# A change to a kernel

A Trainium2 kernel in raw Bass. Each change is traced through the code before it is run; then its result is given, and at the end why.

## The inputs

From the reference program:

~~~python
kernel_name = 'mk_rec_standalone_d1_rec_r8_1b6151'
~~~

The reference program's inputs, by name, type and shape:

~~~text
r_user_dense: float32 [1024, 25]
r_user_id: int32 [1024]
r_item_id: int32 [1024]
r_item_category: int32 [1024]
r_item_dur_bkt: int32 [1024]
r_item_dense: float32 [1024, 3]
r_history_seq: int32 [1024, 200]
L0_rec_user_W: float32 [25000, 64]
L0_rec_item_W: float32 [62500, 64]
L0_rec_cat_W: float32 [1000, 16]
L0_rec_dur_W: float32 [20, 8]
L0_rec_hist_W: float32 [62501, 64]
L0_rec_aW0: float32 [256, 64]
L0_rec_ab0: float32 [64]
L0_rec_aW1: float32 [64, 32]
L0_rec_ab1: float32 [32]
L0_rec_aW2: float32 [32, 1]
L0_rec_ab2: float32 [1]
L0_rec_mW0: float32 [244, 256]
L0_rec_mb0: float32 [256]
L0_rec_mW1: float32 [256, 128]
L0_rec_mb1: float32 [128]
L0_rec_mW2: float32 [128, 1]
L0_rec_mb2: float32 [1]
~~~

## The kernel

This version passes the check below. Parts that the changes do not touch are left out, as marked.

~~~python
from contextlib import ExitStack
import concourse.bass as bass
from concourse import mybir
ACT = mybir.ActivationFunctionType
ALU = mybir.AluOpType
AX = mybir.AxisListType
F32 = mybir.dt.float32
I32 = mybir.dt.int32
U32 = mybir.dt.uint32
def build_recommender(
    nc, user_dense, user_id, item_id, item_category, item_dur_bkt, item_dense, history_seq,
    user_W, item_W, cat_W, dur_W, hist_W, aW0, ab0, aW1, ab1, aW2, ab2,
    mW0, mb0, mW1, mb1, mW2, mb2, out,
):
    P = 128
    BATCH, HISTORY = history_seq.shape
    TILES = BATCH // P
    D = hist_W.shape[1]
    LAST = hist_W.shape[0] - 1
    LAST_KEY = float(-LAST)
    A0, A1 = aW0.shape[1], aW1.shape[1]
    UNIT = 8
    SLOTS = 2
    HALF = UNIT // 2
    N = HALF * P
    BLOCK = SLOTS * UNIT
    BLOCKS = -(-HISTORY // BLOCK)
    COLS = BLOCKS * BLOCK
# ... lines 29 to 35 stand in the diff
    X_ID = X_UD + UD
    X_POOL = X_ID + ID
    X_DIM = X_POOL + D
    X_IDS = X_DIM
    M0, M1 = mW0.shape[1], mW1.shape[1]
# ... lines 41 to 44 left out
    LAG = 2
    CAT_CHUNKS = -(-cat_W.shape[0] // P)
    CHUNKS = CAT_CHUNKS + 1
    MASKED = -1000000000.0
    def per_row(ap):
        if len(ap.shape) == 1:
            return ap.rearrange("(p t) -> p t", t=TILES)
        return ap.rearrange("(p t) n -> p t n", t=TILES)
    ctx = ExitStack()
    with ctx:
        def sb(name, shape, dt=F32):
            return ctx.enter_context(nc.sbuf_tensor(name, shape, dt))
        def bank(name):
            return ctx.enter_context(nc.psum_tensor(name, [P, N], F32))
        def sem(name):
            return ctx.enter_context(nc.semaphore(name))
        def slot_sems(name):
            return [sem(f"{name}_{s}") for s in range(SLOTS)]
        ids = sb("ids", [P, 4, TILES], I32)
        ids_f = sb("ids_f", [P, 4, TILES])
# ... lines 65 to 84 stand in the diff
        wa = sb("wa", [D, A0])
        wb = sb("wb", [D, A0])
        wd = sb("wd", [D, A0])
# ... lines 88 to 101 left out
        last_row = sb("last_row", [P, D])
        item_term = sb("item_term", [2 * A0, TILES * P])
        feat = sb("feat", [P, SLOTS, UNIT, 2 * D])
# ... lines 105 to 110 left out
        hist = sb("hist", [P, 2, COLS, D])
# ... lines 112 to 117 left out
        last_exp = sb("last_exp", [P, HISTORY])
        last_exp_sum = sb("last_exp_sum", [P, 1])
        own_exp = sb("own_exp", [P, COLS])
# ... lines 121 to 128 stand in the diff
        row_numbers = sb("row_numbers", [P, CAT_CHUNKS])
# ... lines 130 to 134 left out
        m0 = sb("m0", [P, M0 // P, P])
        m1 = sb("m1", [M1, P])
# ... lines 137 to 144 stand in the diff
        p_misc, p_misc2 = bank("p_misc"), bank("p_misc2")
        p_xT = [p_misc[:, 0:P], p_misc[:, P:2 * P]]
# ... lines 147 to 152 stand in the diff
        mlp_loaded = sem("mlp_loaded")
        weights_cleared = sem("weights_cleared")
# ... lines 155 to 166 stand in the diff
        cleared = sem("cleared")
# ... lines 168 to 171 left out
        last_feat = sem("last_feat")
# ... lines 173 to 180 left out
        last_l2 = sem("last_l2")
# ... lines 182 to 187 stand in the diff
        hist_kept = slot_sems("hist_kept")
        transposed_lo = slot_sems("transposed_lo")
        transposed_hi = slot_sems("transposed_hi")
        copied_lo = slot_sems("copied_lo")
        copied_hi = slot_sems("copied_hi")
# ... lines 193 to 201 left out
        dve_passed = sem("dve_passed")
        block_sorted = sem("block_sorted")
        pool_step = sem("pool_step")
        tile_step = sem("tile_step")
# ... lines 206 to 208 left out
        x_taken = sem("x_taken")
        diagonals_ready = sem("diagonals_ready")
        x_transposed = sem("x_transposed")
# ... lines 212 to 219 left out
        m2_summed = sem("m2_summed")
# ... lines 221 to 226 stand in the diff
            return (columns + (BLOCK - 1)) >> 4
        block_registers = {}
        def block_at(eng, group, n):
# ... lines 230 to 243 stand in the diff
                (cd_rows[:, 0:full, 0:C_DIM], cat_W[0:full * P, :].rearrange("(c p) n -> p c n", p=P)),
                (cd_rows[0:cat_W.shape[0] - full * P, full, 0:C_DIM], cat_W[full * P:, :]),
                (cd_rows[0:dur_W.shape[0], CAT_CHUNKS, C_DIM:CD], dur_W),
                (mw0_lo[:, :], mW0[0:P, :]), (mw0_hi[0:X_HI, :], mW0[P + CD:, :]), (mw0_hi[CD_AT:X_K, :], mW0[P:P + CD, :]),
                (mw1[:, :, :], mW1.rearrange("(c p) n -> p c n", p=P)), (mw2[:, :], mW2),
# ... lines 249 to 263 stand in the diff
            nc.gpsimd.memset(w2[:, :], 0.0).then_inc(weights_cleared, 1)
            nc.gpsimd.memset(identity[:, :], 0.0).then_inc(identity_step, 1)
            pool.wait_ge(identity_step, 1)
            nc.gpsimd.affine_select(out=identity[:, :], in_=identity[:, :], compare_op=ALU.not_equal, fill=1.0,
                                    base=0, pattern=[[-1, P]], channel_multiplier=1).then_inc(identity_step, 1)
# ... lines 269 to 304 stand in the diff
                            x_taken, xT_copied, m0_ready, m1_ready, z_ready):
                act.sem_inc(counted, 1)
# ... lines 307 to 354 left out
            def exponentials(t):
                act.wait_ge(max_ready, t + 1)
# ... lines 357 to 363 stand in the diff
                act.wait_ge(transposed_hi[s], g + 1)
                nc.scalar.activation(featT[:, s, N:2 * N], p_hi[:, :], ACT.Copy).then_inc(copied_hi[s], 1)
# ... lines 366 to 371 left out
                else:
                    put_scores(0, g, (t & 1) * COLS + v * BLOCK)
                    act.reg_mov(late_at, act.snap((t & 1) * COLS + v * BLOCK + UNIT))
            def take_x(t):
# ... lines 376 to 382 stand in the diff
                    ins = nc.scalar.activation(ids_diagonal[:, n, :], identity[:, :], ACT.Copy,
                                               scale=x_now[:, X_IDS + n:X_IDS + n + 1])
# ... lines 385 to 436 left out
            act.wait_ge(z_ready, TILES + LAG + 1)
            nc.scalar.activation(z, z, ACT.Exp, scale=-1.0, bias=neg_mbias2[:, :]).then_inc(exp_z, 1)
        @block.tensor
        def _(pe):
            for counted in (*transposed_lo, *transposed_hi, *layer0_done, *layer1_done, *layer2_done,
# ... lines 442 to 456 stand in the diff
            for c in range(2):
                nc.tensor.matmul(p_h0[c][:, :], w_item[:, :], itemT[:, c * N:(c + 1) * N],
                                 start=True, stop=True).then_inc(item_term_summed, 1)
            pe.wait_ge(last_feat, 2)
            for c, dst in enumerate((p_lo, p_hi)):
                for k in range(HALF):
                    last = nc.tensor.transpose(dst[:, k * P:(k + 1) * P], last_unit[:, c * HALF + k, :], identity[:, :])
# ... lines 464 to 494 left out
            def pe_unit(g, s):
# ... lines 496 to 501 left out
                for k in range(HALF):
                    last = nc.tensor.transpose(p_hi[:, k * P:(k + 1) * P], feat[:, s, HALF + k, :], identity[:, :])
# ... lines 504 to 511 left out
                layer2(1 - s, g)
# ... lines 513 to 518 stand in the diff
                for n in range(2):
                    last = nc.tensor.matmul(p_ids[:, n * P:(n + 1) * P], ones[:, :], ids_diagonal[:, n, :],
                                            start=True, stop=True)
                last.then_inc(x_transposed, 1)
            def sum_cd(t):
                pe.wait_ge(z_ready, t + 1)
                pe.wait_ge(one_hot_ready, t + 2)
                for c in range(CHUNKS):
                    last = nc.tensor.matmul(p_cd, cd_rows[:, c, :], one_hot[:, c, :], start=(c == 0), stop=(c == CHUNKS - 1))
# ... lines 528 to 571 left out
        def _(dve):
            for counted in (*index_ready, *product_ready, *copied_lo, *item_added, block_sorted, history_pooled):
                dve.sem_inc(counted, 1)
            dve.sem_inc(sort_step, 4)
            dve.sem_inc(one_hot_ready, 1)
            dve.sem_inc(pool_step, 3)
            for never_written, value in ((ones, 1.0), (masked, MASKED), (own_exp, 0.0), (pooled, 0.0), (scores, 0.0),
# ... lines 579 to 600 stand in the diff
            dve.wait_ge(keys_step, 3)
            nc.vector.tensor_tensor(wrapped[:, :, :], wrapped[:, :, :], history[:, :, :], ALU.add).then_inc(keys_step, 1)
            dve.wait_ge(keys_step, 4)
# ... lines 604 to 606 left out
            nc.vector.scalar_tensor_tensor(out=keys[:, 0:TILES, :], in0=history[:, :, :], scalar=0.0,
                                           in1=wrapped[:, :, :], op0=ALU.is_equal, op1=ALU.subtract).then_inc(keys_step, 1)
            dve.wait_ge(keys_step, 6)
            for t in range(TILES):
# ... lines 611 to 618 stand in the diff
                    dve.wait_ge(sort_step, sorted_before * 4 + 2 * s)
                    dve.sem_inc(dve_passed, 1)
                    nc.vector.max(out=top[:, s, :], in_=unsorted[:, :]).then_inc(sort_step, 1)
# ... lines 622 to 625 left out
                columns = bass.ds(v * BLOCK, BLOCK)
# ... lines 627 to 633 left out
            def pool_block(t, v, pooled_before):
# ... lines 635 to 641 left out
                nc.vector.tensor_reduce(part[:, :], weighted[:, :, :].rearrange("p c d -> p d c"), op=ALU.add,
                                        axis=AX.X).then_inc(pool_step, 1)
                dve.wait_ge(pool_step, pooled_before * 3 + 2)
# ... lines 645 to 674 stand in the diff
                nc.vector.tensor_tensor(w_item[:, h * A0:(h + 1) * A0], wb[:, :], wd[:, :],
                                        ALU.subtract).then_inc(fold_step, 1)
            dve.wait_ge(items_transposed, 1)
            nc.vector.tensor_copy(itemT[:, 0:N], p_lo[0:D, :]).then_inc(itemT_copied, 1)
# ... lines 679 to 685 stand in the diff
            nc.vector.tensor_copy(featT[:, 1, 0:N], p_lo[:, :]).then_inc(last_copied_lo, 1)
            sort_block(0, GROUP - 1, GROUP)
            dve.wait_ge(last_l0, 1)
            for h in range(2):
# ... lines 690 to 695 stand in the diff
                    with dve.If(columns0 > v * BLOCK):
                        sort_block(0, v, v + 1)
            dve.wait_ge(last_l2, 1)
            nc.vector.tensor_scalar(last_score[:, :], p_score[:, 0:TILES], b2[:, :], None, ALU.add).then_inc(last_scored, 1)
            dve.wait_ge(last_scored, 1)
            block_registers[dve] = dve.alloc_register("dve_block")
            base = dve.alloc_register("dve_blocks")
            dve.reg_mov(base, 1)
# ... lines 704 to 709 stand in the diff
                nc.vector.tensor_scalar(padding[:, :].unsqueeze(1), tile_keys, 0.5, None, ALU.is_gt).then_inc(tile_step, 1)
                dve.wait_ge(tile_step, steps_before + 3)
                dve.sem_inc(dve_passed, 1)
                nc.vector.copy_predicated(tile_scores[:, :], padding[:, :], masked[:, :]).then_inc(tile_step, 1)
# ... lines 714 to 717 left out
                nc.vector.scalar_tensor_tensor(out=last_exp[:, :].unsqueeze(1), in0=tile_keys, scalar=LAST_KEY,
                                               in1=expd[:, :].unsqueeze(1), op0=ALU.is_le, op1=ALU.mult,
                                               accum_out=last_exp_sum[:, :]).then_inc(tile_step, 1)
                dve.wait_ge(tile_step, steps_before + 6)
                nc.vector.tensor_tensor(own_exp[:, 0:HISTORY], expd[:, :], last_exp[:, :], ALU.subtract).then_inc(tile_step, 1)
                nc.vector.tensor_scalar(pooled[:, :], last_row[:, :], last_exp_sum[:, :], None, ALU.mult).then_inc(tile_step, 1)
# ... lines 724 to 733 stand in the diff
                dve.wait_ge(transposed_lo[s], g + 1)
# ... lines 735 to 754 left out
            with dve.Fori(0, TILES) as t:
                columns_before, columns, columns_next, columns_most = (
                    dve.snap(register, min_val=0, max_val=HISTORY) for register in columns_at)
                before = dve.snap(base, min_val=1, max_val=(TILES - 1) * BLOCKS + 1)
# ... lines 759 to 766 stand in the diff
                dve.sem_inc(dve_passed, 1)
# ... lines 768 to 773 stand in the diff
                        if v == 0:
                            dve.wait_ge(scored[1], before + 1)
# ... lines 776 to 781 stand in the diff
                        columns_later = columns_of(dve, t + 3)
                        columns_most_later = dve.value_load(needed_most[0:1, bass.ds(t + 1, 1)], min_val=0, max_val=HISTORY)
# ... lines 784 to 813 left out
            columns = columns_of(dve, TILES)
            blocks_done = dve.snap(base, min_val=1, max_val=TILES * BLOCKS + 1)
            pooled_before = dve.snap(pooled_base, min_val=1, max_val=TILES * BLOCKS + 1)
# ... lines 817 to 822 stand in the diff
                    mark_ids(TILES)
            with dve.If(columns > LEAST):
                with dve.Fori(1, GROUPS) as group:
                    with dve.If(columns > group * (GROUP * BLOCK)):
                        with dve.Fori(0, GROUP) as n:
                            with dve.If(columns > (group * GROUP + n) * BLOCK):
# ... lines 829 to 839 stand in the diff
# ... lines 840 to 856 left out
~~~

## The check

Each version is built for the chip and then run in the instruction-level simulator with its race detector on. The run must end, and the outputs must be finite and agree with the reference within bounds. A version can fail by a data race, a semaphore race, a deadlock, NaN or inf, wrong values, a read of memory that it has not written, or a refusal by the build. The simulator fills memory that was never written with NaN and refuses most reads of bytes that still belong to an earlier tile.

## Change 1, to the kernel above

~~~diff
--- before.py
+++ after.py
@@ -29,7 +29,8 @@
     GROUP = 4
     GROUPS = -(-BLOCKS // GROUP)
     LEAST = GROUP * BLOCK
-    GATHERED = 16 * UNIT
+    STARTS = BLOCK // HALF + 1
+    DIGIT = 16
     C_DIM, DUR_DIM = cat_W.shape[1], dur_W.shape[1]
     UD, ID = user_dense.shape[1], item_dense.shape[1]
     X_UD = 2 * D
@@ -65,20 +66,31 @@
         ids_clamped = sb("ids_clamped", [P, 2, TILES], U32)
         history = sb("history", [P, TILES, HISTORY], I32)
         wrapped = sb("wrapped", [P, TILES, HISTORY])
-        keys = sb("keys", [P, TILES + 1, HISTORY])
+        keys = sb("keys", [P, TILES, HISTORY])
+        keys_next = sb("keys_next", [P, HISTORY])
         unsorted = sb("unsorted", [P, HISTORY])
         top = sb("top", [P, SLOTS, UNIT])
         keys_sorted = sb("keys_sorted", [P, TILES + 2, COLS])
         index_sorted = sb("index_sorted", [P, ((TILES + 1) * BLOCKS + 1) * BLOCK], U32)
         index_unit = sb("index_unit", [P, SLOTS, UNIT], U32)
         counts = sb("counts", [P, TILES])
+        numbers_i = sb("numbers_i", [P, 2, TILES], I32)
+        numbers = sb("numbers", [P, 2, TILES])
+        rank_by = sb("rank_by", [P, TILES])
+        beats = sb("beats", [P, TILES, TILES])
+        rank = sb("rank", [P, TILES])
+        row_of = sb("row_of", [P, TILES + LAG + 2, TILES])
+        ids_picked = sb("ids_picked", [P, 4, TILES])
+        counts_picked = sb("counts_picked", [P, TILES])
+        half_starts_i = sb("half_starts_i", [1, STARTS], I32)
+        half_starts = sb("half_starts", [1, STARTS])
+        passing = sb("passing", [1, STARTS, TILES])
+        passing_tiles = sb("passing_tiles", [1, STARTS])
+        digits = sb("digits", [1, STARTS])
+        packed_f = sb("packed_f", [1, 1])
+        packed = sb("packed", [1, 1], I32)
         counts_max = sb("counts_max", [TILES, 1])
         needed = sb("needed", [1, TILES + 3], I32)
-        block_starts_i = sb("block_starts_i", [1, BLOCKS], I32)
-        block_starts = sb("block_starts", [1, BLOCKS])
-        block_needed = sb("block_needed", [1, TILES, BLOCKS])
-        blocks_total_f = sb("blocks_total_f", [1, 1])
-        blocks_total = sb("blocks_total", [1, 1], I32)
         needed_most = sb("needed_most", [1, TILES + 1], I32)
         identity = sb("identity", [P, P])
         masked = sb("masked", [P, HISTORY])
@@ -121,8 +133,9 @@
         weighted = sb("weighted", [P, BLOCK, D])
         part = sb("part", [P, D])
         pooled = sb("pooled", [P, D])
-        x_slots = sb("x_slots", [P, TILES + LAG, X_DIM + 2])
+        x_slots = sb("x_slots", [P, TILES + LAG, 2 * D + 2])
         x = x_slots[:, LAG:, :]
+        x_rows = sb("x_rows", [P, TILES, D + UD + ID])
         x_now = sb("x_now", [P, X_DIM + 2])
         ones = sb("ones", [P, P])
         row_numbers_i = sb("row_numbers_i", [P, CAT_CHUNKS], I32)
@@ -137,8 +150,11 @@
         neg_mbias2 = sb("neg_mbias2", [P, 1])
         z_slots = sb("z_slots", [P, TILES + LAG])
         z = z_slots[:, LAG:]
+        scores_out = sb("scores_out", [P, TILES])
         itemT = one_hot[0:D, 0:TILES, :].rearrange("d t p -> d (t p)")
-        last_unit = wrapped[:, :, :].rearrange("p t c -> p (t c)")[:, 0:UNIT * 2 * D].rearrange("p (k d) -> p k d", k=UNIT)
+        last_unit = hist[:, 1, 0:2 * UNIT, :].rearrange("p (k a) d -> p k (a d)", a=2)
+        picked = wrapped[:, :, :]
+        picked_flat = wrapped[:, :, :].rearrange("p t c -> p (t c)")
         p_lo, p_hi = bank("p_lo"), bank("p_hi")
         p_h0 = [bank("p_h0_0"), bank("p_h0_1")]
         p_h1, p_score = bank("p_h1"), bank("p_score")
@@ -147,6 +163,7 @@
         p_ids = p_misc[:, 2 * P:4 * P]
         p_m0, p_m1 = p_misc2[:, 0:2 * P], p_misc2[:, 2 * P:3 * P]
         p_cd, p_z = p_misc2[CD_AT:CD_AT + CD, 3 * P:4 * P], p_misc2[:, 3 * P:3 * P + 1]
+        user_ids_loaded = sem("user_ids_loaded")
         ids_loaded = sem("ids_loaded")
         history_loaded = sem("history_loaded")
         attention_weights_loaded = sem("attention_weights_loaded")
@@ -155,12 +172,15 @@
         identity_step = sem("identity_step")
         mlp_cleared = sem("mlp_cleared")
         ids_step = sem("ids_step")
+        clamp_step = sem("clamp_step")
         numbers_step = sem("numbers_step")
         keys_step = sem("keys_step")
         counts_step = sem("counts_step")
         counts_transposed = sem("counts_transposed")
         needed_ready = sem("needed_ready")
-        total_ready = sem("total_ready")
+        order_step = sem("order_step")
+        pick_step = sem("pick_step")
+        features_picked = sem("features_picked")
         items_landed = sem("items_landed")
         users_landed = sem("users_landed")
         fold_step = sem("fold_step")
@@ -182,6 +202,9 @@
         last_scored = sem("last_scored")
         landed = slot_sems("landed")
         index_ready = slot_sems("index_ready")
+        filled = slot_sems("filled")
+        rows_ready = slot_sems("rows_ready")
+        sp_passed = sem("sp_passed")
         pool_passed = sem("pool_passed")
         act_passed = sem("act_passed")
         product_ready = slot_sems("product_ready")
@@ -221,6 +244,7 @@
         z_ready = sem("z_ready")
         sigmoid_step = sem("sigmoid_step")
         exp_z = sem("exp_z")
+        unsort_step = sem("unsort_step")
         out_stored = sem("out_stored")
         block = ctx.enter_context(nc.Block())
         def blocks_of(columns):
@@ -230,14 +254,23 @@
             eng.reg_mov(block_registers[eng], eng.snap(group * GROUP + n))
             return eng.snap(block_registers[eng], min_val=0, max_val=BLOCKS - 1)
         def item_of(t):
-            return x_slots[:, bass.ds(t + LAG, 1), D:2 * D]
+            return x_slots[:, bass.ds(t + LAG, 1), 0:D]
         def columns_of(eng, t):
             return eng.value_load(needed[0:1, bass.ds(t, 1)], min_val=0, max_val=HISTORY)
+        def load_passing(eng, name):
+            tiles_passing = [eng.alloc_register(f"{name}_tiles_passing_{n}") for n in range(STARTS)]
+            packed_tiles = eng.value_load(packed[0:1, 0:1], min_val=0, max_val=DIGIT ** STARTS - 1)
+            for n in range(STARTS):
+                eng.reg_mov(tiles_passing[n], eng.snap((packed_tiles >> (4 * n)) & (DIGIT - 1)))
+            return tiles_passing
+        MLP_LOADS = 16 * (12 + M0 // P)
+        ATTENTION_LOADS = 16 * 14
         @block.sync
         def _(sp):
-            for n, table_ids in enumerate((item_id, user_id, item_category, item_dur_bkt)):
+            sp.dma_start(ids[:, 1, :], per_row(user_id)).then_inc(user_ids_loaded, 16)
+            sp.dma_start(history[:, :, :], per_row(history_seq)).then_inc(history_loaded, 16)
+            for n, table_ids in ((0, item_id), (2, item_category), (3, item_dur_bkt)):
                 sp.dma_start(ids[:, n, :], per_row(table_ids)).then_inc(ids_loaded, 16)
-            sp.dma_start(history[:, :, :], per_row(history_seq)).then_inc(history_loaded, 16)
             sp.wait_ge(mlp_cleared, 1)
             full = cat_W.shape[0] // P
             for dst, src in (
@@ -249,15 +282,64 @@
                 *((mbias0[:, m:m + 1], mb0[m * P:(m + 1) * P].rearrange("(p a) -> p a", a=1)) for m in range(M0 // P)),
                 (mbias1[:, :], mb1.rearrange("(p a) -> p a", a=1)),
                 (mbias2[:, :], mb2.rearrange("(p a) -> p a", a=1).broadcast_to([P, 1])),
-                (x[:, :, X_UD:X_UD + UD], per_row(user_dense)),
-                (x[:, :, X_UD + UD:X_POOL], per_row(item_dense)),
+                (x_rows[:, :, D:D + UD], per_row(user_dense)),
+                (x_rows[:, :, D + UD:], per_row(item_dense)),
             ):
                 sp.dma_start(dst, src).then_inc(mlp_loaded, 16)
-            sp.wait_ge(sigmoid_step, 2)
-            sp.dma_start(per_row(out), z).then_inc(out_stored, 16)
+            base = sp.alloc_register("sp_blocks")
+            sp.reg_mov(base, 1)
+            blocks_now = sp.alloc_register("sp_blocks_now")
+            landed_count = [sp.alloc_register(f"sp_landed_{s}") for s in range(SLOTS)]
+            filled_count = [sp.alloc_register(f"sp_filled_{s}") for s in range(SLOTS)]
+            for register in (*landed_count, *filled_count):
+                sp.reg_mov(register, 0)
+            sp.wait_ge(attention_weights_loaded, ATTENTION_LOADS)
+            sp.wait_ge(needed_ready, 2)
+            tiles_passing = load_passing(sp, "sp")
+            def gathered(s, columns):
+                sp.reg_add(landed_count[s], landed_count[s], 16 * columns)
+            def pass_on(s):
+                sp.wait_ge(landed[s], landed_count[s])
+                sp.sem_inc(rows_ready[s], 1)
+            def pass_on_block():
+                for s in range(SLOTS):
+                    gathered(s, UNIT)
+                    pass_on(s)
+            def fill(g, s, start):
+                sp.wait_ge(hist_kept[s], g)
+                sp.wait_ge(transposed_hi[s], g)
+                sp.sem_inc(sp_passed, 1)
+                sp.dma_start(feat[:, s, start:UNIT, 0:D],
+                             last_row[:, :].unsqueeze(1).broadcast_to([P, UNIT - start, D])).then_inc(filled[s], 16)
+                sp.reg_add(filled_count[s], filled_count[s], 16)
+                sp.wait_ge(filled[s], filled_count[s])
+                sp.sem_inc(sp_passed, 1)
+            with sp.Fori(0, TILES) as t:
+                passing_at = [sp.snap(register, min_val=0, max_val=DIGIT - 1) for register in tiles_passing]
+                before = sp.snap(base, min_val=1, max_val=(TILES - 1) * BLOCKS + 1)
+                sp.reg_mov(blocks_now, GROUP)
+                for v in range(GROUP - 1):
+                    pass_on_block()
+                for s in range(SLOTS):
+                    with sp.If(passing_at[2 * s] > t):
+                        with sp.If(passing_at[2 * s + 1] > t):
+                            gathered(s, UNIT)
+                        with sp.Else():
+                            fill(before + (GROUP - 1), s, HALF)
+                            gathered(s, HALF)
+                    with sp.Else():
+                        fill(before + (GROUP - 1), s, 0)
+                    pass_on(s)
+                with sp.If(passing_at[4] > t):
+                    columns = columns_of(sp, t + 1)
+                    with sp.Fori(GROUP, BLOCKS) as v:
+                        with sp.If(columns > v * BLOCK):
+                            pass_on_block()
+                    sp.reg_mov(blocks_now, sp.snap(blocks_of(columns)))
+                sp.reg_add(base, base, blocks_now)
+            sp.wait_ge(unsort_step, 2)
+            sp.dma_start(per_row(out), scores_out[:, :]).then_inc(out_stored, 16)
             sp.wait_ge(out_stored, 16)
-        MLP_LOADS = 16 * (12 + M0 // P)
-        ATTENTION_LOADS = 16 * 14
         @block.gpsimd
         def _(pool):
             nc.gpsimd.memset(w1[:, :], 0.0).then_inc(weights_cleared, 1)
@@ -269,36 +351,66 @@
             nc.gpsimd.memset(cd_rows[:, :, :], 0.0)
             nc.gpsimd.memset(mw0_hi[:, :], 0.0).then_inc(mlp_cleared, 1)
             nc.gpsimd.iota(row_numbers_i[:, :], pattern=[[P, CAT_CHUNKS]], base=0, channel_multiplier=1).then_inc(numbers_step, 1)
-            nc.gpsimd.iota(block_starts_i[:, :], pattern=[[BLOCK, BLOCKS]], base=0, channel_multiplier=0).then_inc(numbers_step, 1)
+            nc.gpsimd.iota(half_starts_i[:, :], pattern=[[HALF, STARTS]], base=LEAST - BLOCK, channel_multiplier=0).then_inc(numbers_step, 1)
+            nc.gpsimd.iota(numbers_i[:, 0, :], pattern=[[-1, TILES]], base=TILES - 1, channel_multiplier=0).then_inc(numbers_step, 1)
+            nc.gpsimd.iota(numbers_i[:, 1, :], pattern=[[1, TILES]], base=0, channel_multiplier=0).then_inc(numbers_step, 1)
+            pool.wait_ge(ids_step, 1)
+            for t in range(TILES):
+                pool.indirect_dma_start(
+                    x_rows[:, t, 0:D], None, user_W,
+                    bass.IndirectOffsetOnAxis(ap=ids_clamped[:, 1, t:t + 1], axis=0),
+                ).then_inc(users_landed, 16)
             nc.gpsimd.memset(keys_sorted[:, :, :], LAST_KEY).then_inc(cleared, 1)
-            pool.wait_ge(ids_step, 3)
-            for n, (table, at, landing) in enumerate(((item_W, D, items_landed), (user_W, 0, users_landed))):
-                for t in range(TILES):
+            pool.wait_ge(ids_step, 2)
+            for t in range(TILES):
+                pool.indirect_dma_start(
+                    x[:, t, 0:D], None, item_W,
+                    bass.IndirectOffsetOnAxis(ap=ids_clamped[:, 0, t:t + 1], axis=0),
+                ).then_inc(items_landed, 16)
+            def slot_free(g, s):
+                pool.wait_ge(hist_kept[s], g)
+                pool.wait_ge(transposed_hi[s], g)
+                pool.wait_ge(index_ready[s], g + 1)
+                pool.sem_inc(pool_passed, 1)
+            def gather(s, columns):
+                for k in columns:
                     pool.indirect_dma_start(
-                        x[:, t, at:at + D], None, table,
-                        bass.IndirectOffsetOnAxis(ap=ids_clamped[:, n, t:t + 1], axis=0),
-                    ).then_inc(landing, 16)
+                        feat[:, s, k, 0:D], None, hist_W,
+                        bass.IndirectOffsetOnAxis(ap=index_unit[:, s, k:k + 1], axis=0),
+                    ).then_inc(landed[s], 16)
             def gather_block(g):
                 for s in range(SLOTS):
-                    pool.wait_ge(hist_kept[s], g)
-                    pool.wait_ge(transposed_hi[s], g)
-                    pool.wait_ge(index_ready[s], g + 1)
-                    pool.sem_inc(pool_passed, 1)
-                    for k in range(UNIT):
-                        pool.indirect_dma_start(
-                            feat[:, s, k, 0:D], None, hist_W,
-                            bass.IndirectOffsetOnAxis(ap=index_unit[:, s, k:k + 1], axis=0),
-                        ).then_inc(landed[s], 16)
-            with pool.Fori(1, TILES * GROUP + 1) as g:
-                gather_block(g)
-            pool.wait_ge(total_ready, 1)
-            total = pool.value_load(blocks_total[0:1, 0:1], min_val=1, max_val=TILES * BLOCKS)
-            with pool.If(total > TILES * GROUP):
-                with pool.Fori(0, TILES * (BLOCKS - GROUP) // GROUP) as group:
-                    with pool.If(total > group * GROUP + TILES * GROUP):
-                        with pool.Fori(0, GROUP) as n:
-                            with pool.If(total > group * GROUP + n + TILES * GROUP):
-                                gather_block(group * GROUP + n + (TILES * GROUP + 1))
+                    slot_free(g, s)
+                    gather(s, range(UNIT))
+            base = pool.alloc_register("pool_blocks")
+            pool.reg_mov(base, 1)
+            blocks_now = pool.alloc_register("pool_blocks_now")
+            pool.wait_ge(needed_ready, 2)
+            tiles_passing = load_passing(pool, "pool")
+            with pool.Fori(0, TILES) as t:
+                passing_at = [pool.snap(register, min_val=0, max_val=DIGIT - 1) for register in tiles_passing]
+                before = pool.snap(base, min_val=1, max_val=(TILES - 1) * BLOCKS + 1)
+                pool.reg_mov(blocks_now, GROUP)
+                for v in range(GROUP - 1):
+                    gather_block(before + v)
+                last = before + (GROUP - 1)
+                slot_free(last, 0)
+                with pool.If(passing_at[0] > t):
+                    gather(0, range(0, HALF))
+                    with pool.If(passing_at[1] > t):
+                        gather(0, range(HALF, UNIT))
+                slot_free(last, 1)
+                with pool.If(passing_at[2] > t):
+                    gather(1, range(0, HALF))
+                    with pool.If(passing_at[3] > t):
+                        gather(1, range(HALF, UNIT))
+                        with pool.If(passing_at[4] > t):
+                            columns = pool.value_load(needed[0:1, bass.ds(t + 1, 1)], min_val=LEAST, max_val=HISTORY)
+                            with pool.Fori(GROUP, BLOCKS) as v:
+                                with pool.If(columns > v * BLOCK):
+                                    gather_block(before + v)
+                            pool.reg_mov(blocks_now, pool.snap(blocks_of(columns)))
+                pool.reg_add(base, base, blocks_now)
         @block.scalar
         def _(act):
             for counted in (*hist_kept, *copied_hi, *relu0_done, *relu1_done, *scored,
@@ -357,7 +469,7 @@
                 nc.scalar.activation(expd[:, :], tile_scores[:, :], ACT.Exp,
                                      bias=neg_max[:, :], accum_out=exp_sum[:, :]).then_inc(exp_ready, 1)
             def act_unit(t, v, g, s, between=lambda: None):
-                act.wait_ge(landed[s], g * GATHERED)
+                act.wait_ge(rows_ready[s], g)
                 nc.scalar.activation(
                     hist[:, bass.ds(t & 1, 1), bass.ds(v * BLOCK + s * UNIT, UNIT), :].rearrange("p a c d -> p (a c) d"),
                     feat[:, s, :, 0:D], ACT.Copy).then_inc(hist_kept[s], 1)
@@ -376,7 +488,8 @@
                 if isinstance(t, int):
                     act.wait_ge(history_pooled, t + 1)
                 act.wait_ge(x_transposed, t + 1)
-                nc.scalar.activation(x_now[:, :].unsqueeze(1), x_slots[:, bass.ds(t, 1), :], ACT.Copy).then_inc(x_taken, 1)
+                nc.scalar.activation(x_now[:, D:2 * D].unsqueeze(1), x_slots[:, bass.ds(t, 1), 0:D], ACT.Copy)
+                nc.scalar.activation(x_now[:, X_POOL:].unsqueeze(1), x_slots[:, bass.ds(t, 1), D:], ACT.Copy).then_inc(x_taken, 1)
                 act.wait_ge(x_taken, t + 2)
                 act.sem_inc(act_passed, 1)
                 for n in range(2):
@@ -442,15 +555,15 @@
                             x_transposed, cd_summed, m0_summed, m1_summed, m2_summed):
                 pe.sem_inc(counted, 1)
             pe.wait_ge(identity_step, 2)
-            pe.wait_ge(counts_step, 1)
-            nc.tensor.transpose(p_misc[0:TILES, 0:P], counts[:, :], identity[:, :]).then_inc(counts_transposed, 1)
+            pe.wait_ge(order_step, 8)
+            nc.tensor.transpose(p_misc[0:TILES, 0:P], counts_picked[:, :], identity[:, :]).then_inc(counts_transposed, 1)
             pe.wait_ge(counts_step, 2)
             nc.tensor.matmul(p_misc2[0:1, 0:TILES], counts_max[:, :], identity[0:TILES, 0:TILES],
                              start=True, stop=True).then_inc(counts_transposed, 1)
             pe.wait_ge(items_landed, 16 * TILES)
             for c, dst in enumerate((p_lo, p_hi)):
                 for k in range(HALF):
-                    last = nc.tensor.transpose(dst[0:D, k * P:(k + 1) * P], x[:, c * HALF + k, D:2 * D], identity[:, :])
+                    last = nc.tensor.transpose(dst[0:D, k * P:(k + 1) * P], x[:, c * HALF + k, 0:D], identity[:, :])
                 last.then_inc(items_transposed, 1)
             pe.wait_ge(fold_step, 3)
             pe.wait_ge(itemT_copied, 2)
@@ -513,6 +626,7 @@
             def transpose_x(t):
                 pe.wait_ge(one_hot_ready, t + 1)
                 pe.wait_ge(xT_copied, t + 1)
+                pe.wait_ge(features_picked, t + 1)
                 pe.wait_ge(diagonals_ready, t + 1)
                 nc.tensor.transpose(p_xT[0], x_now[:, 0:P], identity[:, :])
                 nc.tensor.transpose(p_xT[1][0:X_HI, :], x_now[:, P:X_DIM], identity[:, :])
@@ -579,22 +693,25 @@
                                          (xT_hi, 0.0)):
                 nc.vector.memset(never_written[:, :], value).then_inc(cleared, 1)
             nc.vector.memset(x_slots[:, 0:LAG, :], 0.0).then_inc(cleared, 1)
-            dve.wait_ge(ids_loaded, 16 * 4)
-            tables = (item_W, user_W, cat_W, dur_W)
-            for n, table in enumerate(tables):
-                last = nc.vector.tensor_scalar(ids_f[:, n, :], ids[:, n, :], 0.0, float(table.shape[0]), ALU.is_lt, ALU.mult)
-            last.then_inc(ids_step, 1)
-            dve.wait_ge(ids_step, 1)
-            nc.vector.tensor_tensor(ids_f[:, :, :], ids_f[:, :, :], ids[:, :, :], ALU.add).then_inc(ids_step, 1)
-            dve.wait_ge(ids_step, 2)
-            for n, table in enumerate(tables):
-                clamped = ids_clamped[:, n, :] if n < 2 else x[:, :, X_IDS + n - 2]
-                last = nc.vector.tensor_scalar(clamped, ids_f[:, n, :], 0.0, float(table.shape[0] - 1), ALU.max, ALU.min)
-                if n == 1:
-                    last.then_inc(ids_step, 1)
-            nc.vector.memset(keys[:, TILES, :], LAST_KEY).then_inc(keys_step, 1)
+            for n in range(STARTS):
+                last = nc.vector.memset(digits[:, n:n + 1], float(DIGIT ** n))
+            last.then_inc(cleared, 1)
+            nc.vector.memset(row_of[:, :, :], 0.0).then_inc(cleared, 1)
+            def clamp_ids(n, table, step):
+                nc.vector.tensor_scalar(ids_f[:, n, :], ids[:, n, :], 0.0, float(table.shape[0]), ALU.is_lt, ALU.mult).then_inc(clamp_step, 1)
+                dve.wait_ge(clamp_step, step + 1)
+                nc.vector.tensor_tensor(ids_f[:, n, :], ids_f[:, n, :], ids[:, n, :], ALU.add).then_inc(clamp_step, 1)
+                dve.wait_ge(clamp_step, step + 2)
+                return nc.vector.tensor_scalar(ids_clamped[:, 1, :] if n == 1 else ids_f[:, n, :], ids_f[:, n, :], 0.0,
+                                               float(table.shape[0] - 1), ALU.max, ALU.min)
+            dve.wait_ge(user_ids_loaded, 16)
+            clamp_ids(1, user_W, 0).then_inc(ids_step, 1)
             nc.vector.memset(needed[:, 0:TILES + 1], 0)
-            nc.vector.memset(needed[:, TILES + 1:TILES + 3], LEAST).then_inc(keys_step, 1)
+            nc.vector.memset(needed[:, TILES + 1:TILES + 3], LEAST).then_inc(keys_step, 2)
+            dve.wait_ge(numbers_step, 4)
+            nc.vector.tensor_copy(row_numbers[:, :], row_numbers_i[:, :])
+            nc.vector.tensor_copy(half_starts[:, :], half_starts_i[:, :])
+            nc.vector.tensor_copy(numbers[:, :, :], numbers_i[:, :, :]).then_inc(order_step, 1)
             dve.wait_ge(history_loaded, 16)
             nc.vector.tensor_scalar(wrapped[:, :, :], history[:, :, :], 0.0, float(LAST + 1), ALU.is_lt,
                                     ALU.mult).then_inc(keys_step, 1)
@@ -611,8 +728,61 @@
                 last = nc.vector.tensor_scalar(wrapped[:, t, :], keys[:, t, :], LAST_KEY, 0.0, ALU.is_gt, ALU.add,
                                                accum_out=counts[:, t:t + 1])
             last.then_inc(counts_step, 1)
-            def load_keys(t):
-                return nc.vector.tensor_copy(unsorted[:, :].unsqueeze(1), keys[:, bass.ds(t, 1), :])
+            dve.wait_ge(order_step, 1)
+            dve.wait_ge(counts_step, 1)
+            nc.vector.scalar_tensor_tensor(out=rank_by[:, :], in0=counts[:, :], scalar=float(TILES), in1=numbers[:, 0, :],
+                                           op0=ALU.mult, op1=ALU.add).then_inc(order_step, 1)
+            dve.wait_ge(ids_loaded, 16 * 3)
+            for step, (n, table) in enumerate(((0, item_W), (2, cat_W), (3, dur_W)), 1):
+                last = clamp_ids(n, table, 2 * step)
+            last.then_inc(order_step, 1)
+            dve.wait_ge(order_step, 3)
+            by_row = [P, TILES, TILES]
+            nc.vector.tensor_tensor(beats[:, :, :], rank_by[:, :].unsqueeze(1).broadcast_to(by_row),
+                                    rank_by[:, :].unsqueeze(2).broadcast_to(by_row), ALU.is_gt).then_inc(order_step, 1)
+            dve.wait_ge(order_step, 4)
+            nc.vector.tensor_reduce(rank[:, :], beats[:, :, :], op=ALU.add, axis=AX.X).then_inc(order_step, 1)
+            dve.wait_ge(order_step, 5)
+            dve.wait_ge(cleared, 9)
+            nc.vector.tensor_tensor(row_of[:, LAG:LAG + TILES, :], rank[:, :].unsqueeze(1).broadcast_to(by_row),
+                                    numbers[:, 1, :].unsqueeze(2).broadcast_to(by_row), ALU.is_equal).then_inc(order_step, 1)
+            dve.wait_ge(order_step, 6)
+            tile_rows = row_of[:, LAG:LAG + TILES, :]
+            id_products = picked_flat[:, 0:4 * TILES * TILES].rearrange("p (n t r) -> p n t r", n=4, t=TILES)
+            count_products = picked_flat[:, 4 * TILES * TILES:5 * TILES * TILES].rearrange("p (t r) -> p t r", t=TILES)
+            nc.vector.tensor_tensor(id_products, ids_f[:, :, :].unsqueeze(2).broadcast_to([P, 4, TILES, TILES]),
+                                    tile_rows.unsqueeze(1).broadcast_to([P, 4, TILES, TILES]), ALU.mult)
+            nc.vector.tensor_tensor(count_products, counts[:, :].unsqueeze(1).broadcast_to(by_row), tile_rows,
+                                    ALU.mult).then_inc(order_step, 1)
+            dve.wait_ge(order_step, 7)
+            nc.vector.tensor_reduce(ids_picked[:, :, :], id_products, op=ALU.add, axis=AX.X)
+            nc.vector.tensor_reduce(counts_picked[:, :], count_products, op=ALU.add, axis=AX.X).then_inc(order_step, 1)
+            dve.wait_ge(order_step, 8)
+            nc.vector.tensor_copy(ids_clamped[:, 0, :], ids_picked[:, 0, :]).then_inc(ids_step, 1)
+            for n in range(2):
+                nc.vector.tensor_copy(x[:, :, 2 * D + n], ids_picked[:, 2 + n, :])
+            def pick_keys(t):
+                return nc.vector.tensor_tensor(picked, keys[:, :, :],
+                                               row_of[:, bass.ds(t + LAG, 1), :].rearrange("p a r -> p (a r)").unsqueeze(2)
+                                               .broadcast_to([P, TILES, HISTORY]), ALU.mult)
+            def sum_keys(destination):
+                return nc.vector.tensor_reduce(destination, picked.rearrange("p r c -> p c r"), op=ALU.add, axis=AX.X)
+            def load_keys():
+                return nc.vector.tensor_copy(unsorted[:, :], keys_next[:, :])
+            def pick_features(t, picks):
+                dve.wait_ge(x_transposed, t + 1)
+                dve.wait_ge(pick_step, picks)
+                dve.sem_inc(dve_passed, 1)
+                products = picked_flat[:, 0:TILES * (D + UD + ID)].rearrange("p (r c) -> p r c", r=TILES)
+                nc.vector.tensor_tensor(products, x_rows[:, :, :],
+                                        row_of[:, bass.ds(t, 1), :].rearrange("p a r -> p (a r)").unsqueeze(2)
+                                        .broadcast_to([P, TILES, D + UD + ID]), ALU.mult).then_inc(pick_step, 1)
+                dve.wait_ge(pick_step, picks + 1)
+                for destination, source in ((x_now[:, 0:D], products[:, :, 0:D]), (x_now[:, X_UD:X_POOL], products[:, :, D:])):
+                    last = nc.vector.tensor_reduce(destination, source.rearrange("p r c -> p c r"), op=ALU.add, axis=AX.X)
+                last.then_inc(features_picked, 1)
+                dve.wait_ge(features_picked, t + 1)
+                dve.sem_inc(pick_step, 1)
             def sort_block(t, v, sorted_before):
                 dve.wait_ge(block_sorted, sorted_before)
                 for s in range(SLOTS):
@@ -645,30 +815,32 @@
                 nc.vector.tensor_tensor(pooled[:, :], pooled[:, :], part[:, :], ALU.add).then_inc(pool_step, 1)
                 dve.wait_ge(pool_step, pooled_before * 3 + 3)
                 dve.sem_inc(dve_passed, 1)
-            dve.wait_ge(cleared, 8)
-            load_keys(0).then_inc(keys_step, 1)
+            pick_keys(0).then_inc(keys_step, 1)
             dve.wait_ge(keys_step, 7)
+            sum_keys(unsorted[:, :]).then_inc(keys_step, 1)
+            dve.wait_ge(keys_step, 8)
+            dve.wait_ge(cleared, 10)
             sort_block(0, 0, 1)
             for s in range(SLOTS):
                 take_indices(s, 0, 2)
             dve.wait_ge(counts_transposed, 1)
             nc.vector.reduce_max(counts_max[:, :], p_misc[0:TILES, 0:P], AX.X).then_inc(counts_step, 1)
-            dve.wait_ge(numbers_step, 2)
-            nc.vector.tensor_copy(row_numbers[:, :], row_numbers_i[:, :])
-            nc.vector.tensor_copy(block_starts[:, :], block_starts_i[:, :])
             dve.wait_ge(counts_transposed, 2)
+            by_start = [1, STARTS, TILES]
+            nc.vector.tensor_tensor(passing[:, :, :], p_misc2[0:1, 0:TILES].unsqueeze(1).broadcast_to(by_start),
+                                    half_starts[:, :].unsqueeze(2).broadcast_to(by_start), ALU.is_gt).then_inc(counts_step, 1)
             nc.vector.tensor_scalar(needed[:, 1:TILES + 1], p_misc2[0:1, 0:TILES], float(LEAST), None, ALU.max).then_inc(needed_ready, 1)
             dve.wait_ge(needed_ready, 1)
-            nc.vector.tensor_tensor(block_needed[:, :, :], needed[:, 1:TILES + 1].unsqueeze(2).broadcast_to([1, TILES, BLOCKS]),
-                                    block_starts[:, :].unsqueeze(1).broadcast_to([1, TILES, BLOCKS]),
-                                    ALU.is_gt).then_inc(counts_step, 1)
             nc.vector.tensor_tensor(needed_most[:, :], needed[:, 0:TILES + 1], needed[:, 1:TILES + 2], ALU.max).then_inc(counts_step, 1)
             dve.wait_ge(counts_step, 4)
-            nc.vector.tensor_reduce(blocks_total_f[:, :], block_needed[:, :, :].rearrange("a t v -> a (t v)"), op=ALU.add,
-                                    axis=AX.X).then_inc(counts_step, 1)
+            nc.vector.tensor_reduce(passing_tiles[:, :], passing[:, :, :], op=ALU.add, axis=AX.X).then_inc(counts_step, 1)
             nc.vector.tensor_tensor(needed_most[:, :], needed_most[:, :], needed[:, 2:TILES + 3], ALU.max).then_inc(counts_step, 1)
             dve.wait_ge(counts_step, 6)
-            nc.vector.tensor_copy(blocks_total[:, :], blocks_total_f[:, :]).then_inc(total_ready, 1)
+            nc.vector.tensor_tensor(passing_tiles[:, :], passing_tiles[:, :], digits[:, :], ALU.mult).then_inc(counts_step, 1)
+            dve.wait_ge(counts_step, 7)
+            nc.vector.tensor_reduce(packed_f[:, :], passing_tiles[:, :], op=ALU.add, axis=AX.X).then_inc(counts_step, 1)
+            dve.wait_ge(counts_step, 8)
+            nc.vector.tensor_copy(packed[:, :], packed_f[:, :]).then_inc(needed_ready, 1)
             dve.wait_ge(attention_weights_loaded, ATTENTION_LOADS)
             nc.vector.tensor_tensor(w0[0:D, :], wa[:, :], wd[:, :], ALU.add).then_inc(fold_step, 1)
             for h in range(2):
@@ -679,7 +851,7 @@
             last_rows = last_row[:, :].unsqueeze(1).broadcast_to([P, TILES, D])
             nc.vector.tensor_copy(last_unit[:, :, 0:D], last_rows).then_inc(last_feat, 1)
             dve.wait_ge(items_landed, 16 * TILES)
-            nc.vector.tensor_tensor(last_unit[:, :, D:2 * D], last_rows, x[:, :, D:2 * D], ALU.mult).then_inc(last_feat, 1)
+            nc.vector.tensor_tensor(last_unit[:, :, D:2 * D], last_rows, x[:, :, 0:D], ALU.mult).then_inc(last_feat, 1)
             for v in range(1, GROUP - 1):
                 sort_block(0, v, v + 1)
             dve.wait_ge(last_transposed, 1)
@@ -690,6 +862,9 @@
                 part_rows = slice(h * A0, (h + 1) * A0)
                 nc.vector.tensor_tensor(h0[part_rows, 1, :], p_h0[1][part_rows, :], item_term[part_rows, h * N:(h + 1) * N],
                                         ALU.add).then_inc(last_added, 1)
+            pick_keys(1).then_inc(pick_step, 1)
+            dve.wait_ge(pick_step, 1)
+            sum_keys(keys_next[:, :]).then_inc(pick_step, 1)
             columns0 = columns_of(dve, 1)
             with dve.If(columns0 > LEAST):
                 with dve.Fori(GROUP, BLOCKS) as v:
@@ -704,6 +879,7 @@
             pooled_base = dve.alloc_register("dve_blocks_pooled")
             dve.reg_mov(pooled_base, 1)
             TILE_STEPS = 8
+            TILE_PICKS = 4
             def softmax(t, steps_before):
                 tile_keys = keys_sorted[:, bass.ds(t, 1), 0:HISTORY]
                 nc.vector.tensor_copy(tile_scores[:, :], scores[:, bass.ds(((t + 1) & 1) * COLS, HISTORY)]).then_inc(tile_step, 1)
@@ -724,10 +900,10 @@
                 dve.wait_ge(tile_step, steps_before + 8)
                 dve.sem_inc(dve_passed, 1)
             def finish_pooling(t):
-                nc.vector.tensor_scalar(x_slots[:, bass.ds(t, 1), X_POOL:X_DIM], pooled[:, :].unsqueeze(1),
+                nc.vector.tensor_scalar(x_slots[:, bass.ds(t, 1), D:2 * D], pooled[:, :].unsqueeze(1),
                                         inv_sum[:, :], None, ALU.mult).then_inc(history_pooled, 1)
             def dve_unit(t, g, s, sorted_count, between):
-                dve.wait_ge(landed[s], g * GATHERED)
+                dve.wait_ge(rows_ready[s], g)
                 nc.vector.tensor_tensor(feat[:, s, :, D:2 * D], feat[:, s, :, 0:D], item_of(t).broadcast_to([P, UNIT, D]),
                                         ALU.mult).then_inc(product_ready[s], 1)
                 take_indices(s, g, sorted_count)
@@ -759,8 +935,10 @@
                 sorted_before = dve.snap(before + blocks_of(columns))
                 pooled_before = dve.snap(pooled_base, min_val=1, max_val=TILES * BLOCKS + 1)
                 steps_before = dve.snap(t * TILE_STEPS)
+                picks = dve.snap(t * TILE_PICKS + 2)
                 dve.wait_ge(sort_step, sorted_before * 4)
-                load_keys(t + 1).then_inc(tile_step, 1)
+                dve.wait_ge(pick_step, picks)
+                load_keys().then_inc(tile_step, 1)
                 nc.vector.tensor_copy(scores[:, bass.ds((t & 1) * COLS, COLS)],
                                       last_score[:, bass.ds(t, 1)].broadcast_to([P, COLS])).then_inc(scores_reset, 1)
                 dve.wait_ge(tile_step, steps_before + 1)
@@ -768,6 +946,8 @@
                 for v in range(GROUP):
                     def sort_next():
                         sort_block(t + 1, v, sorted_before + v)
+                        if v == 0:
+                            pick_features(t, picks)
                         if v == 1:
                             mark_ids(t)
                     def pool_last():
@@ -776,6 +956,12 @@
                             softmax(t, steps_before)
                         with dve.If(columns_before > v * BLOCK):
                             pool_block(t + 1, v, pooled_before + v)
+                        if v == 2:
+                            dve.wait_ge(pick_step, picks + 2)
+                            pick_keys(t + 2).then_inc(pick_step, 1)
+                        if v == 3:
+                            dve.wait_ge(pick_step, picks + 3)
+                            sum_keys(keys_next[:, :]).then_inc(pick_step, 1)
                     dve_unit(t, before + v, 0, sorted_before + (v > 0), sort_next)
                     dve_unit(t, before + v, 1, sorted_before + (v > 0), pool_last)
                     if v == 2:
@@ -817,6 +1003,7 @@
             dve.wait_ge(scored[0], blocks_done)
             dve.wait_ge(scored[1], blocks_done + 1)
             softmax(TILES, TILES * TILE_STEPS - 1)
+            pick_features(TILES, TILES * TILE_PICKS + 2)
             for v in range(GROUP):
                 pool_block(TILES - 1, v, pooled_before + v)
                 if v == 1:
@@ -829,11 +1016,17 @@
                                 v = block_at(dve, group, n)
                                 pool_block(TILES - 1, v, pooled_before + v)
             finish_pooling(TILES + 1)
+            pick_features(TILES + 1, TILES * TILE_PICKS + 4)
             mark_ids(TILES + 1)
             dve.wait_ge(exp_z, 1)
             nc.vector.tensor_scalar(z, z, 1.0, None, ALU.add).then_inc(exp_z, 1)
             dve.wait_ge(exp_z, 2)
             nc.vector.reciprocal(z, z).then_inc(sigmoid_step, 1)
+            dve.wait_ge(sigmoid_step, 2)
+            nc.vector.tensor_tensor(beats[:, :, :], z.unsqueeze(1).broadcast_to(by_row),
+                                    tile_rows.rearrange("p t r -> p r t"), ALU.mult).then_inc(unsort_step, 1)
+            dve.wait_ge(unsort_step, 1)
+            nc.vector.tensor_reduce(scores_out[:, :], beats[:, :, :], op=ALU.add, axis=AX.X).then_inc(unsort_step, 1)
 _INS = ['r_user_dense', 'r_user_id', 'r_item_id', 'r_item_category', 'r_item_dur_bkt', 'r_item_dense', 'r_history_seq',
         'L0_rec_user_W', 'L0_rec_item_W', 'L0_rec_cat_W', 'L0_rec_dur_W', 'L0_rec_hist_W',
         'L0_rec_aW0', 'L0_rec_ab0', 'L0_rec_aW1', 'L0_rec_ab1', 'L0_rec_aW2', 'L0_rec_ab2',
~~~

### Trace

1. The diff, in order.
   - Constants: GATHERED goes; STARTS = 16/4 + 1 = 5 and DIGIT = 16 come.
   - Buffers: `keys` loses its extra row. New are `keys_next`, rank, pick and packing buffers, `x_rows` and `scores_out`; `x_slots` narrows to 2D+2. `last_unit` moves from `wrapped` to `hist[:, 1, 0:16, :]`, and `picked` takes over `wrapped`.
   - Semaphores: `user_ids_loaded`, `clamp_step`, `order_step`, `pick_step`, `features_picked`, `filled`, `rows_ready`, `sp_passed`, `unsort_step`; `total_ready` goes.
   - SP: loads reordered; a loop now waits on `landed`, fills unused columns and increments `rows_ready`.
   - Pool: four iotas, user gathers first, history gathers skipped by half-unit.
   - ACT: waits `rows_ready`; `take_x` copies two pieces.
   - PE: transposes `counts_picked`, waits `features_picked`.
   - DVE: ranks rows per partition, picks keys and features by one-hot products, packs counts, unsorts the scores.

2. Ranking. `items_transposed` runs over 2 × HALF tiles, so TILES = 8. `rank_by` = 8·count + (7−t), distinct in every partition. `beats[a,b]` is `rank_by[b] > rank_by[a]`; the reduction over b counts the rows ahead of a. `row_of[LAG+t, r]` is `rank[r] == t`, a permutation. The final product is z[t]·row_of[t,r], reduced over t, which restores row r. Multiplying by 0 or 1 and adding is exact for fp32. The maps are right.

3. `cleared`. DVE adds six in the list (ones, masked, own_exp, pooled, scores, xT_hi), then x_slots, digits and row_of: nine. Pool's keys_sorted makes ten. Can `dve.wait_ge(cleared, 9)` be met by eight DVE increments plus Pool's? Pool's memset now stands behind `pool.wait_ge(ids_step, 1)`. That increment comes from the third clamp instruction, issued on DVE after the row_of memset and behind clamp_step waits. The Trainium skill gives VectorE a strict FIFO queue, so Pool's increment follows the nine. The later wait for 10 covers keys_sorted before the first sort.

4. Step counters. `clamp_step`: user waits 1 and 2, then bases 2, 4, 6 give waits 3–4, 5–6, 7–8. `order_step` goes 1 numbers, 2 rank_by, 3 clamps, 4 beats, 5 rank, 6 row_of, 7 products, 8 picks, each waited where read. `keys_step` gets `then_inc(keys_step, 2)`, replacing two single increments, so wait 3 still follows the first wrapped op; pick gives 7, sum gives 8. `counts_step` reaches 8 with every in-place update behind 4, 6 or 7. `numbers_step` receives four and waits for four.

5. `picked` shares `wrapped`. Id products use 5·64 = 320 elements. The old `last_unit` needed 8·2D inside TILES·HISTORY; 2D fills 128 partitions after the transpose, so HISTORY ≥ 128. Features need 8·(64+UD+ID). X_HI = 64+UD+ID sits within 128 rows, so it fits. The id product has three free dimensions (n, t, r); the skill's page on scalar operands names tensor_tensor's layout as three 3-D patterns, and its SBUF page puts the channel count outside those step pairs. It is legal on that reading.

6. `pick_step`. Before the loop: 1, then 2. At t = 0, picks = 2: `load_keys` waits 2; features give 3, then `sem_inc` gives 4; v = 2 waits 4 and gives 5; v = 3 waits 5 and gives 6. At t = 7, picks = 30 and the end is 34. The tail waits 34 and 36. `pick_keys(t + 2)` reaches row_of index 11 of 12. Row 11 and row 10 are zero, so the dummy tile sorts zeros; its indices are finite and its units are never gathered.

7. Packed counts. Starts are 48, 52, 56, 60, 64. Each count is at most 8, below 16; the sum is below 2^20, exact in fp32. Counts per rank descend in every partition, so tile maxima descend and `passing > t` selects exactly the tiles above the start.

8. SP against Pool. At t = 0, before = 1. Pool's units g = 1..3 gather 8 columns per slot, 128 on `landed[s]`; SP adds 128 and waits. For g = 4 the branches agree: slot 0 uses passing 0 and 1, slot 1 uses 2 and 3. Fill columns are the complement of gathered ones. Could a second unit's gathers blur the count? Pool waits `hist_kept[s]` for g, which ACT gives only after SP's `rows_ready` for the unit before. SP's fill waits `hist_kept` and `transposed_hi` for g too. Extra blocks use the same `columns > v * BLOCK` and both add `blocks_of(columns)`. On a middle trip the bases stay equal, and on t = 7 too. Unfilled weight is zero because own_exp excludes keys at LAST_KEY, and filled rows are the last row. No cycle shows: `needed_ready` 2 needs only DVE and PE prologue work. `wait_ge` is given a raw register; nothing printed shows that refused.

9. `last_unit` in `hist[:, 1]`: does ACT overwrite it early? The first write to half 1 is at t = 1, after `transposed_hi` waits of t = 0, which PE issues after the last_unit transposes. Pooling at t = 0 is guarded by `columns_before > v * BLOCK` with `columns_before` = 0 there.

10. `x_now`. DVE writes 0:D and X_UD:X_POOL; ACT writes D:2D and X_POOL onward (D+2 wide, matching D:2D+2). All are disjoint. Both writers wait `x_transposed` t+1, PE waits `features_picked` t+1 and diagonals. A cycle would need PE to call `transpose_x(t)` before the unit that releases DVE's v = 0 work; the call is in left-out lines, and `mark_ids(t)` at v = 1 shows only that it precedes that.

11. `x_rows` is the moved read. Pool's user gathers signal `users_landed`, SP's dense loads signal `mlp_loaded`. Before its read of `x_rows`, `pick_features` waits only `x_transposed` and `pick_step`. Is there a DVE wait on either landing? No printed DVE line has one; the waits on both semaphores lie in left-out lines, possibly on ACT or PE. PE's table loads also need `mlp_loaded`, and `transposed_lo` would pass such an order on to DVE. For `users_landed` the order cannot be read. This stays open, a possible data race rather than a shown one.

12. Output: DVE waits `sigmoid_step` 2, then `unsort_step` 1; SP waits 2 before storing `scores_out`. Closed.

13. Weighing: every printed count, index and layout closes. The riskiest new access is DVE's read of `x_rows` at t = 0; no printed line closes it, and the printed lines do not show it unordered. Next is the placement of `transpose_x`. The forecast is a pass, with a data race as the main alternative.

Verdict before the run: it passes the check (chance of passing: 64 in 100).

### Result

The version passed the check.

## Why change 1 passed

A near version failed with a data race:

~~~text
RaceCondition: Single-core race (core 0)
WRITE(counts_picked) without proper synchronization with prior op READ(counts_picked) which is PE instruction #1, but this WRITE is only synchronized with PE instructions through #0.
Prior Instruction I-1080 :  PE Matmult wait:S[counts_step]>=1 out=[dt.float32@p_misc_set:[[512, 8], [1, 128]]] in=[dt.float32@identity_set:[[128, 128], [1, 128]], dt.float32@counts_picked_set:[[8, 128], [1, 8]]] start_tensor_calc=True stop_tensor_calc=True is_transpose=True tile_size=(128, 32) tile_position=(0, 0)  update:S[counts_transposed]++1
[cut]
~~~

From that version to this one (the hunks that bear on the fault; 9 others are left out):

~~~diff
--- before.py
+++ after.py
@@ -515,5 +556,5 @@
                 pe.sem_inc(counted, 1)
             pe.wait_ge(identity_step, 2)
-            pe.wait_ge(counts_step, 1)
+            pe.wait_ge(order_step, 8)
             nc.tensor.transpose(p_misc[0:TILES, 0:P], counts_picked[:, :], identity[:, :]).then_inc(counts_transposed, 1)
             pe.wait_ge(counts_step, 2)
~~~

The easiest place to break was PE's first transpose. The change swaps its operand from `counts` to `counts_picked`, which DVE produces much later. The old kernel's `pe.wait_ge(counts_step, 1)` was right there, because `last.then_inc(counts_step, 1)` marks the end of `counts`.

The near version kept that wait while reading `counts_picked`. After `counts_step` 1, DVE must still issue `rank_by`, the clamps, `beats`, `rank`, `row_of` and the products before it writes `counts_picked`. The message names the pair: I-1080, a PE Matmult with `wait:S[counts_step]>=1`, reads `counts_picked`, and the later WRITE is synchronised with PE only through #0.

This version waits `pe.wait_ge(order_step, 8)`. The eighth increment hangs on the reduction that writes `counts_picked`, and the printed increments of `order_step` are all DVE's and number eight, so no other increment can meet the wait.

The deciding rule comes from the message: a write and a read of the same bytes by two engines need a wait between them. The skill agrees that engines order only through semaphores. Nine other hunks of the near diff are not printed; the message names only this pair, and the separate effect of those hunks was not run.

On a chip. No chip run of this version is shown, and a pass in the simulator leaves that open.

The trace in hindsight. Two details of the trace are false, and neither changes its verdict. Step 8 says that `needed_ready` 2 needs only DVE and PE prologue work; DVE reaches it also behind Pool's iotas (`dve.wait_ge(numbers_step, 4)`), Pool's `keys_sorted` memset (`dve.wait_ge(cleared, 10)`) and SP's loads of the ids and the history. All of these stand before Pool's and SP's own waits for `needed_ready`, so they make no cycle. Step 5 gives 320 elements to the id products; `id_products` takes 4·64 = 256 and `count_products` the other 64.

Step 4 decided it, but only in general words: order_step "8 picks, each waited where read" covers `pe.wait_ge(order_step, 8)` without quoting that line or testing PE's wait against the older `counts_step`. Step 13 named `x_rows` as riskiest and left it unclosed.

Steps 10 and 11 rested on left-out lines; so did step 12, since only one increment of `sigmoid_step` is printed and the wait is for 2. Step 8 left the register operand of `sp.wait_ge(landed[s], landed_count[s])` to the builder. The pass settles, for the simulator, that this builds, that the loops end and that `x_rows` is not raced on; which line orders it stays unseen.

To carry over. When a change replaces a cross-engine operand with one derived later, check that the consumer's wait covers the instruction that writes the new operand, not just the one that marked the old operand ready.
